# Re-pipelining the first layer's attention loop: half of each strip's scores and masking move one strip earlier, across the Activation, Vector and Tensor streams

A Trainium2 kernel in raw Bass, reviewed for correctness before it was run.

## The reference

~~~python
import numpy as np
import jax
import jax.numpy as jnp
def _softmax(x, axis=-1):
    return jax.nn.softmax(x, axis=axis)
def _gelu(x):
    return jax.nn.gelu(x, approximate=True)
def _silu(x):
    return jax.nn.silu(x)
def _sigmoid(x):
    return jax.nn.sigmoid(x)
def _layernorm(x, axis=-1, eps=1e-05):
    m = jnp.mean(x, axis=axis, keepdims=True)
    v = jnp.var(x, axis=axis, keepdims=True)
    return (x - m) / jnp.sqrt(v + eps)
def _scatter_add(tgt, idx, src, axis=0):
    return tgt.at[idx].add(src)
def _segment_sum(src, seg, n):
    return jax.ops.segment_sum(src, seg, n)
kernel_name = 'mk_adj_preln_d2_adj_r2_84d26c'
def setup_inputs(seed: int=0):
    np.random.seed(seed)
    _w = jnp.asarray
    def _rec_inputs():
        import jax
        import jax.numpy as jnp
        _gk = jax.random.key(seed)
        x = -0.0005207 + 1.001 * jax.random.normal(jax.random.fold_in(_gk, 1), (4096, 128), jnp.float32)
        _a = jax.random.bernoulli(jax.random.fold_in(_gk, 2), 0.00195312, (4096, 4096))
        _a = jnp.logical_or(_a, jnp.swapaxes(_a, -1, -2))
        _a = jnp.logical_or(_a, jnp.eye(4096, dtype=bool))
        adj = _a.astype(jnp.int32)
        return (x, adj)
    x, adj = _rec_inputs()
    def _L0_gnn_setup():
        import math
        import jax, jax.numpy as jnp
        import numpy as np
        N = 4096
        F_IN = 128
        F_OUT = 128
        key = jax.random.key(seed)
        ks = jax.random.split(key, 9)
        s = 1.0 / math.sqrt(F_IN)
        return {'x': jax.random.normal(ks[0], (N, F_IN), dtype=jnp.float32), 'adj': jax.random.randint(ks[1], (N, N), 0, 2, dtype=jnp.int32), 'Wq': jax.random.uniform(ks[2], (F_OUT, F_IN), jnp.float32, -s, s), 'bq': jax.random.uniform(ks[3], (F_OUT,), jnp.float32, -s, s), 'Wk': jax.random.uniform(ks[4], (F_OUT, F_IN), jnp.float32, -s, s), 'bk': jax.random.uniform(ks[5], (F_OUT,), jnp.float32, -s, s), 'Wv': jax.random.uniform(ks[6], (F_OUT, F_IN), jnp.float32, -s, s), 'bv': jax.random.uniform(ks[7], (F_OUT,), jnp.float32, -s, s)}
    _L0_gnn_all = _L0_gnn_setup()
    _L0_gnn_in = {k: v for k, v in _L0_gnn_all.items() if k in ('Wq', 'bq', 'Wk', 'bk', 'Wv', 'bv')}
    del _L0_gnn_all
    def _L1_gnn_setup():
        import jax, jax.numpy as jnp
        import numpy as np
        NEG_INF = -9000000000000000.0
        key = jax.random.key(seed)
        k1, k2, k3, k4 = jax.random.split(key, 4)
        N, F = (4096, 128)
        node = jax.random.normal(k1, (N, F), dtype=jnp.float32)
        adj = jax.random.randint(k2, (N, N), 0, 2, dtype=jnp.int32)
        W = jax.random.normal(k3, (F, F), dtype=jnp.float32) * (1.0 / np.sqrt(F))
        a = jax.random.normal(k4, (2 * F, 1), dtype=jnp.float32) * (1.0 / np.sqrt(F))
        return {'node': node, 'adj': adj, 'W': W, 'a': a}
    _L1_gnn_all = _L1_gnn_setup()
    _L1_gnn_in = {k: v for k, v in _L1_gnn_all.items() if k in ('W', 'a')}
    del _L1_gnn_all
    return {'x': x, 'adj': adj, 'L0_gnn_Wq': _L0_gnn_in['Wq'], 'L0_gnn_bq': _L0_gnn_in['bq'], 'L0_gnn_Wk': _L0_gnn_in['Wk'], 'L0_gnn_bk': _L0_gnn_in['bk'], 'L0_gnn_Wv': _L0_gnn_in['Wv'], 'L0_gnn_bv': _L0_gnn_in['bv'], 'L1_gnn_W': _L1_gnn_in['W'], 'L1_gnn_a': _L1_gnn_in['a']}
def reference(x, adj, L0_gnn_Wq, L0_gnn_bq, L0_gnn_Wk, L0_gnn_bk, L0_gnn_Wv, L0_gnn_bv, L1_gnn_W, L1_gnn_a):
    import jax
    import jax.numpy as jnp
    def _L0_gnn_ref(x, adj, Wq, bq, Wk, bk, Wv, bv):
        import math
        import jax, jax.numpy as jnp
        import numpy as np
        N = 4096
        F_IN = 128
        F_OUT = 128
        q = x @ Wq.T + bq
        k = x @ Wk.T + bk
        v = x @ Wv.T + bv
        d = q.shape[-1]
        scores = q @ k.T / jnp.sqrt(jnp.asarray(d, q.dtype))
        neg = jnp.asarray(-9000000000000000.0, scores.dtype)
        scores = jnp.where(adj > 0, scores, neg)
        attention = jax.nn.softmax(scores, axis=-1)
        att = attention @ v
        return jax.nn.elu(att)
    def _L1_gnn_ref(node, adj, W, a):
        import jax, jax.numpy as jnp
        import numpy as np
        NEG_INF = -9000000000000000.0
        h = node @ W
        Fdim = W.shape[0]
        s1 = h @ a[:Fdim, 0]
        s2 = h @ a[Fdim:, 0]
        e = jax.nn.leaky_relu(s1[:, None] + s2[None, :], negative_slope=0.01)
        e = jnp.where(adj > 0, e, jnp.float32(NEG_INF))
        att = jax.nn.softmax(e, axis=1)
        return h + att @ node
    h = jnp.maximum(_layernorm(x, axis=-1), 0.0)
    x = x + _L0_gnn_ref(h, adj, L0_gnn_Wq, L0_gnn_bq, L0_gnn_Wk, L0_gnn_bk, L0_gnn_Wv, L0_gnn_bv)
    h = jnp.maximum(_layernorm(x, axis=-1), 0.0)
    x = x + _L1_gnn_ref(h, adj, L1_gnn_W, L1_gnn_a)
    return x
_drawn_inputs = setup_inputs
def setup_inputs(seed=0):
    import zlib
    import numpy as np
    out = dict(_drawn_inputs(seed))
    spreads = {}
    factors = {'L0_gnn_Wq': 5.81, 'L0_gnn_bq': 8.0, 'L0_gnn_Wk': 5.347, 'L0_gnn_bk': 8.0}
    for name, (base, spread) in spreads.items():
        noise = np.random.default_rng([zlib.crc32(name.encode()), seed]).standard_normal(out[name].shape)
        drawn = base * np.exp(spread * noise) if base else spread * noise
        out[name] = jnp.asarray(drawn.astype(out[name].dtype))
    for name, factor in factors.items():
        out[name] = (out[name] * factor).astype(out[name].dtype)
    return out
~~~

## The kernel before

This version passed the check below.

Parts that the change does not touch are left out, as marked.

~~~python
from contextlib import ExitStack
import concourse.bass as bass
from concourse import mybir
DT = mybir.dt
F32, F32R, BF16, FP8, I32, U32, U8 = DT.float32, DT.float32r, DT.bfloat16, DT.float8e4, DT.int32, DT.uint32, DT.uint8
ALU = mybir.AluOpType
ACT = mybir.ActivationFunctionType
AX = mybir.AxisListType
N = 4096
D = 128
T = N // D
NC = T // 4
PART = 1024
NP = N // PART
NEG = -9000000000000000.0
LEAK = 0.01
EPS = 1e-5
LOWEST = -3.4028235e38
BYTE = 8
SAFE = 40.0
class Steps:
    def __init__(self, eng, sem, base=0):
        self.eng, self.sem, self.base, self.n = eng, sem, base, 0
    def mark(self, ins):
        self.n += 1
        ins.then_inc(self.sem, 1)
    def wait(self):
        self.eng.wait_ge(self.sem, self.base + self.n)
    def do(self, ins):
        self.mark(ins)
        self.wait()
def wait(eng, sem, value):
    if not isinstance(value, int) or value > 0:
        eng.wait_ge(sem, value)
# ... lines 35 to 38 left out
def norm_and_project(nc, tag, ident, x_sb, stat, xc, sq, hT, weights, jobs, before=None, sems=None):
    sems = {} if sems is None else sems
    def sem(name):
        sems[name] = ctx.enter_context(nc.semaphore(f"{tag}_{name}"))
        return sems[name]
    with ExitStack() as ctx:
# ... lines 45 to 49 left out
        pt = [ctx.enter_context(nc.psum_tensor(f"{tag}_pt{i}", [D, 512], F32)) for i in range(2)]
        pp = [ctx.enter_context(nc.psum_tensor(f"{tag}_pp{i}", [D, 512], F32)) for i in range(2)]
# ... lines 52 to 138 left out
def build(nc, x, adj, wq, bq, wk, bk, wv, bv, w1, a1, out):
# ... lines 140 to 142 left out
    mask_dram = nc.dram_tensor("mask_words_dram", (NC, 4, D, NC, D), U32).ap()
    with ExitStack() as whole:
        def sb(ctx, name, shape, dt):
            return ctx.enter_context(nc.sbuf_tensor(name, shape, dt))
        def pb(ctx, name, shape, dt=F32):
            return ctx.enter_context(nc.psum_tensor(name, shape, dt))
        def sem(name):
            return whole.enter_context(nc.semaphore(name))
# ... lines 151 to 162 left out
        neg_max = sb(whole, "neg_max", [D, 4], F32)
        row_sum = sb(whole, "row_sum", [D, 4, NP], F32)
        pool_gate = sb(whole, "pool_gate", [D, 5], F32)
        gate = sb(whole, "gate", [D, 4 * NP], F32)
        inv_sum = sb(whole, "inv_sum", [D, 2], F32)
        const_ready, loaded, x_in = sem("const_ready"), sem("weights_loaded"), [sem(f"x_in{c}") for c in range(NC)]
        turn_done, turn_read = sem("weight_turned"), sem("turned_copied")
        scaled = sem("wq_scaled")
        with ExitStack() as first:
# ... lines 172 to 176 left out
            with ExitStack() as c1:
# ... lines 178 to 198 left out
                def scale_q(dve, steps):
                    dve.wait_ge(loaded, 16 * len(loads))
                    nc.vector.tensor_scalar(raw[0][:], raw[0][:], float(D) ** -0.5, None, ALU.mult).then_inc(scaled, 1)
                    nc.vector.tensor_scalar(bias[:, 2:3], bias[:, 0:1], float(D) ** -0.5, None, ALU.mult).then_inc(scaled, 1)
                def copy_turned(dve, steps):
                    dve.wait_ge(turn_done, 1)
# ... lines 205 to 218 left out
                def q_product(ps, c):
                    return nc.tensor.matmul(ps[:], turned[0][:], hT[:, cols(c)], start=True, stop=True)
                def q_high(ps, c):
                    return nc.scalar.activation(q_hi[:, cols(c)].bitcast(F32R), ps[:], ACT.Identity, bias=bias[:, 2:3])
# ... lines 223 to 225 left out
                def k_product(ps, c):
                    return nc.tensor.matmul(ps[:], turned[1][:], hT[:, cols(c)], start=True, stop=True)
                def k_high(ps, c):
                    return nc.scalar.activation(k_hi[:, cols(c)], ps[:], ACT.Identity, bias=bias[:, 1:2])
# ... lines 230 to 232 left out
                def v_product(ps, c):
                    for b in range(4):
                        o = ps[:, D * b:D * b + D]
                        nc.tensor.matmul(o, ones_row[:], bv_row[:], start=True, stop=False)
                        last = nc.tensor.matmul(o, hT[:, 512 * c + D * b:512 * c + D * b + D], turned[2][:],
                                                start=False, stop=True)
                    return last
                def v_high(ps, c):
# ... lines 241 to 244 left out
                norm_and_project(nc, "first", ident, x_sb, stat, xc, sq, hT,
# ... lines 246 to 248 left out
                                 before=x_in)
            adj_in, mask_ready = [sem("adj_in_even"), sem("adj_in_odd")], sem("mask_ready")
            q_ready, s_ready, masked = sem("q_strip_ready"), sem("scores_ready"), sem("scores_masked")
            max_ready, exp_done, split_done = sem("max_ready"), sem("exp_done"), sem("split_done")
            t_done, pT_ready, pv_done = sem("p_transposed"), sem("pT_ready"), sem("pv_done")
            acc_out, att_ready, att_exp_ready, epi_done = (
                sem("acc_out"), sem("att_ready"), sem("att_exp_ready"), sem("epilogue_done"))
# ... lines 256 to 259 left out
            STEPS = 5
            with ExitStack() as c2:
                scores = [sb(c2, f"scores{i}", [D, N], F32) for i in range(2)]
                mask = sb(c2, "mask_neg", [D, N], BF16)
                adj_sb = [sb(c2, f"adj_sb{i}", [D, N], I32) for i in range(2)]
                pT = [sb(c2, f"pT{i}", [D, 512], F32) for i in range(4)]
                q_strip = [sb(c2, f"q_strip{i}", [D, 2, D], F32R) for i in range(2)]
                acc_sb = sb(c2, "acc_sb", [D, 2, D], F32)
                att = sb(c2, "att", [D, D], F32)
                att_exp = sb(c2, "att_exp", [D, D], F32)
                att_elu = sb(c2, "att_elu", [D, D], F32)
                ps_s = [pb(c2, f"ps_s{i}", [D, PART]) for i in range(2)]
                ps_t = [pb(c2, f"ps_t{i}", [D, 512]) for i in range(2)]
                ps_a = pb(c2, "ps_acc", [D, 2, D])
                mask_bytes = [sb(c2, f"mask_bytes{i}", [D, N], U8) for i in range(2)]
                mask_words = sb(c2, "mask_words", [D, NC, D], U32)
                ps_m = pb(c2, "ps_mask", [D, 512])
                block = c2.enter_context(nc.Block())
                def all_periods(eng, period):
                    for b in range(4):
                        period(0, b, True)
                    with eng.Fori(1, NC - 1) as c:
                        for b in range(4):
                            period(c, b, True)
                    for b in range(4):
                        period(NC - 1, b, b < 3)
                @block.sync
                def _(sp):
                    def load(c, b):
                        wait(sp, mask_ready, 4 * c + b - 1)
                        wait(sp, bytes_ready, 4 * c + b - 1)
                        sp.dma_start(adj_sb[b % 2][:], adj_tiles[c, b]).then_inc(adj_in[b % 2], 16)
                    def store(c, b):
                        sp.wait_ge(m_words, 2 * (4 * c + b) + 2)
                        sp.dma_start(mask_dram[c, b], mask_words[:]).then_inc(m_stored, 16)
                    load(0, 0)
                    load(0, 1)
                    load(0, 2)
                    store(0, 0)
                    load(0, 3)
                    store(0, 1)
                    with sp.Fori(1, NC) as c:
                        for b in range(4):
                            load(c, b)
                            store(c - 1 if b < 2 else c, (b + 2) % 4)
                    store(NC - 1, 2)
                    store(NC - 1, 3)
                    sp.wait_ge(m_stored, 16 * T)
                @block.gpsimd
                def _(pool):
                    nc.gpsimd.memset(pool_gate[:, 0:1], 0.0).then_inc(gate_ready, 1)
                    pool.wait_ge(gate_ready, 1)
                    def make_bytes(c, b):
                        s = 4 * c + b
                        pool.wait_ge(adj_in[b % 2], 32 * c + 16 * (b // 2 + 1))
                        wait(pool, m_turned, 2 * s - 2)
                        if not isinstance(s, int):
                            nc.gpsimd.tensor_tensor(pool_gate[:, 1 + b:2 + b], pool_gate[:, 0:1], pool_gate[:, 0:1], ALU.add)
                        nc.gpsimd.tensor_scalar(mask_bytes[b % 2][:], adj_sb[b % 2][:], 0.0, None, ALU.is_gt).then_inc(bytes_ready, 1)
                    for b in range(4):
                        make_bytes(0, b)
                    with pool.Fori(1, NC) as c:
                        for b in range(4):
                            make_bytes(c, b)
                @block.scalar
                def _(act):
                    def copy_q(t, par, n):
                        src = bass.ds(t * D, D) if not isinstance(t, int) else slice(t * D, t * D + D)
                        nc.scalar.activation(q_strip[par][:, 0, :], q_hi[:, src], ACT.Copy).then_inc(q_ready, 1)
                        nc.scalar.activation(q_strip[par][:, 1, :], q_lo[:, src], ACT.Copy).then_inc(q_ready, 1)
                    def exps(n, bn, k):
                        if k == 0:
                            act.wait_ge(max_ready, n + 1)
                        sc = scores[bn % 2][:, PART * k:PART * k + PART]
                        nc.scalar.activation(sc, sc, ACT.Exp, bias=neg_max[:, bn:bn + 1],
                                             accum_out=row_sum[:, bn, k:k + 1]).then_inc(exp_done, 1)
                    def copy_pT(s, j):
                        act.wait_ge(t_done, 8 * s + j + 1)
                        wait(act, pv_done, 8 * s + j - 3)
                        nc.scalar.activation(pT[j % 4][:], ps_t[j % 2][:], ACT.Copy).then_inc(pT_ready, 1)
                    def acc_copy(s):
                        act.wait_ge(pv_done, 8 * s + 8)
                        wait(act, att_ready, s)
                        nc.scalar.activation(acc_sb[:], ps_a[:], ACT.Copy).then_inc(acc_out, 1)
                    def elu_exp(s):
                        act.wait_ge(att_ready, s + 1)
                        wait(act, epi_done, s)
                        nc.scalar.activation(att_exp[:], att[:], ACT.Exp).then_inc(att_exp_ready, 1)
                    copy_q(0, 0, 0)
                    copy_q(1, 1, 1)
                    for k in range(NP):
                        exps(0, 0, k)
                    def period(c, b, more):
                        s, bn = 4 * c + b, (b + 1) % 4
                        first = isinstance(c, int) and c == 0 and b == 0
                        if not first:
                            acc_copy(s - 1)
                        for j in range(4):
                            copy_pT(s, j)
                        for j in range(4):
                            if more:
                                exps(s + 1, bn, j)
                            copy_pT(s, 4 + j)
                        if not first:
                            elu_exp(s - 1)
                        if more and not (isinstance(c, int) and c == NC - 1 and b >= 2):
                            act.wait_ge(s_ready, 4 * s + 4)
                            copy_q(s + 2, b % 2, None)
                    all_periods(act, period)
                    acc_copy(T - 1)
                    elu_exp(T - 1)
                @block.vector
                def _(dve):
                    def make_mask(c, b, s):
                        dve.wait_ge(adj_in[b % 2], 16 * (s // 2 + 1) if isinstance(s, int) else 32 * c + 16 * (b // 2 + 1))
                        src = adj_sb[b % 2][:].rearrange("p (c w b) -> p c b w", w=D, b=4)
                        nc.vector.tensor_scalar(mask[:].rearrange("p (c b w) -> p c b w", w=D, b=4), src,
                                                0.0, NEG, ALU.is_le, ALU.mult).then_inc(mask_ready, 1)
                    def add_mask(n, bn, between=None):
                        dve.wait_ge(mask_ready, n + 1)
                        wait(dve, t_done, 8 * n - 8)
                        for k in range(NP):
                            dve.wait_ge(s_ready, 4 * n + k + 1)
                            nc.vector.memset(gate[:, NP * bn + k:NP * bn + k + 1], 0.0)
                            part = slice(PART * k, PART * k + PART)
                            nc.vector.tensor_tensor_reduce(
                                out=scores[bn % 2][:, part], in0=ps_s[k % 2][:], in1=mask[:, part], scale=1.0,
                                scalar=LOWEST, op0=ALU.add, op1=ALU.max, accum_out=row_max[:, bn, k:k + 1]).then_inc(masked, 1)
                            if between and k == 2:
                                between()
                        dve.wait_ge(masked, 4 * n + 4)
                        nc.vector.tensor_reduce(out=neg_max[:, bn:bn + 1], in_=row_max[:, bn, :], axis=AX.X,
                                                op=ALU.max, negate=True).then_inc(max_ready, 1)
                    def split(n, bn):
                        for k in range(NP):
                            dve.wait_ge(exp_done, 4 * n + k + 1)
                            sc = scores[bn % 2][:, PART * k:PART * k + PART]
                            nc.vector.tensor_tensor(low_half(sc), sc, high_half(sc), ALU.subtract).then_inc(split_done, 1)
                    def normalise(s, b):
                        steps = Steps(dve, own, STEPS * s)
                        steps.do(nc.vector.tensor_reduce(out=inv_sum[:, 0:1], in_=row_sum[:, b, :], axis=AX.X, op=ALU.add))
                        steps.do(nc.vector.reciprocal(inv_sum[:, 1:2], inv_sum[:, 0:1]))
                        dve.wait_ge(acc_out, s + 1)
                        wait(dve, att_exp_ready, s)
                        steps.do(nc.vector.tensor_tensor(acc_sb[:, 0, :], acc_sb[:, 0, :], acc_sb[:, 1, :], ALU.add))
                        nc.vector.tensor_scalar(att[:], acc_sb[:, 0, :], inv_sum[:, 1:2], None, ALU.mult).then_inc(att_ready, 1)
                        return steps
                    def add_elu(s, steps):
                        dve.wait_ge(att_exp_ready, s + 1)
                        steps.do(nc.vector.tensor_scalar(att_exp[:], att_exp[:], 1.0, -1.0, ALU.min, ALU.add))
                        steps.do(nc.vector.scalar_tensor_tensor(out=att_elu[:], in0=att[:], scalar=0.0, in1=att_exp[:],
                                                                op0=ALU.max, op1=ALU.add))
                        xs = x_sb[:, s, :] if isinstance(s, int) else x_sb[:, bass.ds(s, 1), :].rearrange("p o f -> p (o f)")
                        nc.vector.tensor_tensor(xs, xs, att_elu[:], ALU.add).then_inc(epi_done, 1)
                    def mask_out(s, h):
                        dve.wait_ge(m_turned, 2 * s + h + 1)
                        if h == 0:
                            wait(dve, m_stored, 16 * s)
                        nc.vector.tensor_scalar(mask_words[:, 4 * h:4 * h + 4, :], ps_m[:].bitcast(U32).rearrange("p (c i) -> p c i", i=D),
                                                3, None, ALU.logical_shift_left).then_inc(m_words, 1)
                    make_mask(0, 0, 0)
                    add_mask(0, 0)
                    split(0, 0)
                    make_mask(0, 1, 1)
                    def period(c, b, more):
                        s, bn = 4 * c + b, (b + 1) % 4
                        first = isinstance(c, int) and c == 0 and b == 0
                        if more:
                            add_mask(s + 1, bn, lambda: mask_out(s, 0))
                        else:
                            mask_out(s, 0)
                        mask_out(s, 1)
                        if not first:
                            steps = normalise(s - 1, (b + 3) % 4)
                        if more:
                            split(s + 1, bn)
                            if not (isinstance(c, int) and c == NC - 1 and b >= 2):
                                dve.wait_ge(masked, 4 * s + 8)
                                make_mask(c + (b + 2) // 4, (b + 2) % 4, s + 2)
                        if not first:
                            add_elu(s - 1, steps)
                    all_periods(dve, period)
                    steps = normalise(T - 1, 3)
                    add_elu(T - 1, steps)
                @block.tensor
                def _(pe):
                    def make_scores(n, bn, k):
                        if k == 0:
                            pe.wait_ge(q_ready, 2 * n + 2)
                        wait(pe, masked, 4 * n + k - 1)
                        q = q_strip[bn % 2]
                        for h in range(2):
                            col = slice(PART * k + 512 * h, PART * k + 512 * h + 512)
                            o = ps_s[k % 2][:, 512 * h:512 * h + 512]
                            nc.tensor.matmul(o, q[:, 0, :], k_hi[:, col], start=True, stop=False)
                            nc.tensor.matmul(o, q[:, 0, :], k_lo[:, col], start=False, stop=False)
                            last = nc.tensor.matmul(o, q[:, 1, :], k_hi[:, col], start=False, stop=True)
                        last.then_inc(s_ready, 1)
                    def transpose(s, b, j):
                        if j % 2 == 0:
                            pe.wait_ge(split_done, 4 * s + j // 2 + 1)
                        wait(pe, pT_ready, 8 * s + j - 1)
                        for i in range(4):
                            col = 512 * j + D * i
                            last = nc.tensor.transpose(ps_t[j % 2][:, D * i:D * i + D], scores[b % 2][:, col:col + D], ident[:])
                        last.then_inc(t_done, 1)
                    def times_v(s, j):
                        pe.wait_ge(pT_ready, 8 * s + j + 1)
                        if j == 0:
                            wait(pe, acc_out, s)
                        for i in range(4):
                            words = pT[j % 4][:, D * i:D * i + D]
                            t = 4 * j + i
                            nc.tensor.matmul(ps_a[:], high_half(words), v_parts[:, t, :, :], start=(t == 0), stop=False)
                            last = nc.tensor.matmul(ps_a[:, 0, :], low_half(words), v_parts[:, t, 0, :], start=False,
                                                    stop=(t == T - 1))
                        last.then_inc(pv_done, 1)
                    for k in range(NP):
                        make_scores(0, 0, k)
                    def turn_mask(s, b, h):
                        if h == 0:
                            pe.wait_ge(bytes_ready, s + 1)
                        wait(pe, m_words, 2 * s + h)
                        words = mask_bytes[b % 2][:].bitcast(F32)
                        for i in range(4):
                            col = 512 * h + D * i
                            last = nc.tensor.transpose(ps_m[:, D * i:D * i + D], words[:, col:col + D], ident[:])
                        last.then_inc(m_turned, 1)
                    def period(c, b, more):
                        s, bn = 4 * c + b, (b + 1) % 4
                        parts = [lambda k=k: make_scores(s + 1, bn, k) for k in range(NP)] if more else []
                        for _ in range(2):
                            if parts:
                                parts.pop(0)()
                        for j in range(NC):
                            transpose(s, b, j)
                            if parts:
                                parts.pop(0)()
                            if j >= 2:
                                times_v(s, j - 2)
                            if j in (1, 4):
                                turn_mask(s, b, j // 4)
                        times_v(s, NC - 2)
                        times_v(s, NC - 1)
                    all_periods(pe, period)
        with ExitStack() as second:
            h_sb = sb(second, "h_sb", [D, T, D], F32)
            s_col = sb(second, "s_col", [D, T, 2], F32)
            w_col = sb(second, "w_col", [D, 2, T], F32)
            s1_row = sb(second, "s1_row", [D, N], F32)
            s2_row = sb(second, "s2_row", [D, N], F32)
            v1 = [sb(second, f"v1_{i}", [D, T, 2, D + 1], BF16) for i in range(2)]
            h_sum = sb(second, "h_sum", [D, D], F32)
            top = sb(second, "top", [D, 2], F32)
            top_turned = sb(second, "top_turned", [2, 1], F32)
            top_diag = sb(second, "top_diag", [2, 2], F32)
            flag = sb(second, "flag", [D, 1], I32)
            safe_f = sb(second, "safe_f", [D, 1], F32)
            with ExitStack() as c3:
                sq2 = sb(c3, "sq2", [D, T, D], F32)
                hT2 = sb(c3, "hT2", [D, N], F32)
                weighted = [sb(c3, f"weighted{i}", [D, 4, D], F32) for i in range(2)]
# ... lines 522 to 529 left out
                def project_a(pe):
                    nc.tensor.matmul(pw2[:, 0:2], turned[3][:], a_cols[:], start=True, stop=True).then_inc(wa_done, 1)
                    pe.wait_ge(wa_ready, 1)
                def copy_wa(dve, steps):
# ... lines 534 to 540 left out
                def s_product(ps, c):
                    for b in range(4):
                        last = nc.tensor.matmul(ps[:, 2 * b:2 * b + 2], hT2[:, 512 * c + D * b:512 * c + D * b + D],
                                                wa[:], start=True, stop=True)
                    return last
                def s_weights(ps, c):
# ... lines 547 to 550 left out
                def weigh(ps, c):
                    for i in range(2):
                        w = w_col[:, i, 4 * c:4 * c + 4]
                        if c and i == 0:
                            nc.vector.wait_ge(lows_done, c)
                        last = nc.vector.tensor_tensor(weighted[i][:], chunk(h_sb, c), w.unsqueeze(2).to_broadcast([D, 4, D]), ALU.mult)
                    return last
                def s1_product(ps, c):
                    return nc.tensor.matmul(ps[:], raw[0][:], hT2[:, 512 * c:512 * c + 512], start=True, stop=True)
                def s1_copy(ps, c):
                    return nc.scalar.activation(s1_row[:, 512 * c:512 * c + 512], ps[:], ACT.Copy)
# ... lines 562 to 565 left out
                def s2_product(ps, c):
                    return nc.tensor.matmul(ps[:], wa_rep[:], hT2[:, 512 * c:512 * c + 512], start=True, stop=True)
                def s2_copy(ps, c):
                    nc.scalar.activation(s2_row[:, 512 * c:512 * c + 512], ps[:], ACT.Copy)
# ... lines 570 to 586 left out
                def hw_product(ps, c):
                    for b in range(4):
                        nc.tensor.matmul(ph[:], ones[:], h_sb[:, 4 * c + b, :], start=(c + b == 0), stop=(c == NC - 1 and b == 3))
                    for b in range(4):
                        last = nc.tensor.matmul(ps[:, D * b:D * b + D], hT2[:, 512 * c + D * b:512 * c + D * b + D],
                                                raw[3][:], start=True, stop=True)
                    return last
                def hw_copy(ps, c):
# ... lines 595 to 597 left out
                def find_top(dve, steps):
                    nc.vector.tensor_copy(h_sum[:], ph[:])
                    nc.vector.tensor_reduce(out=top[:, 0:1], in_=s_col[:, :, 1], axis=AX.X, op=ALU.max)
                    nc.vector.tensor_reduce(out=top[:, 1:2], in_=s_col[:], axis=AX.XY, op=ALU.max,
                                            apply_absolute_value=True).then_inc(top_ready, 1)
                    dve.wait_ge(top_t, 1)
                    steps.do(nc.vector.tensor_reduce(out=top_turned[:], in_=pw2[0:2, 0:D], axis=AX.X, op=ALU.max))
                    nc.vector.tensor_scalar(top_diag[:], ident[0:2, 0:2], top_turned[:], None, ALU.mult).then_inc(top_d, 1)
                    dve.wait_ge(top_b, 1)
                    steps.do(nc.vector.tensor_copy(top[:], pw2[:, 0:2]))
                    steps.do(nc.vector.tensor_scalar(flag[:], top[:, 1:2], SAFE, None, ALU.is_le))
                def spread_top(pe):
                    pe.wait_ge(top_ready, 1)
                    nc.tensor.transpose(pw2[0:2, 0:D], top[:], ident[:]).then_inc(top_t, 1)
                    pe.wait_ge(top_d, 1)
                    nc.tensor.matmul(pw2[:, 0:2], ones[0:2, :], top_diag[:], start=True, stop=True).then_inc(top_b, 1)
                second_sems = {}
                norm_and_project(nc, "second", ident, x_sb, stat, h_sb, sq2, hT2,
# ... lines 616 to 628 left out
            with ExitStack() as c4:
# ... lines 630 to 651 left out
                F_STEPS = 6
                G_STEPS = 5
# ... lines 654 to 668 left out
                def _(sp):
                    def fast(sp):
                        def load(g, par):
                            wait(sp, strip_done, 4 * g - 4)
                            src = mask_dram[g].rearrange("t w c i -> w t c i")
                            sp.dma_start(lower[par][:].rearrange("w (t c i) -> w t c i", t=4, c=NC), src).then_inc(words_in[par], 16)
                        def store(g, b):
                            sp.wait_ge(epi2, 4 * g + b + 1)
                            sp.dma_start(out_tiles[g, b], res[b % 2][:]).then_inc(stored[b % 2], 16)
                        load(0, 0)
                        load(1, 1)
                        def body(g, par, more=True):
                            for b in range(3):
                                store(g, b)
# ... lines 683 to 694 left out
                    def general(sp):
                        def strip(c, b):
                            s = 4 * c + b
                            wait(sp, g_mask, s)
                            sp.dma_start(adj_g, adj_tiles[c, b]).then_inc(g_adj, 16)
                            sp.wait_ge(g_out, s + 1)
# ... lines 701 to 709 left out
                def _(dve):
                    def fast(dve):
# ... lines 712 to 720 left out
                        first_steps = steps.n
                        def cut(g, par):
                            wait(dve, strip_done, 4 * g - 4)
                            b8 = upper[par][:].bitcast(U8).rearrange("w (t c i b) -> w t c i b", t=4, c=NC, b=4)
                            src = (s1_row[:, 512 * g:512 * g + 512] if isinstance(g, int) else
# ... lines 726 to 732 left out
                            dve.wait_ge(cut_done, 2 * g + 1)
                            dve.wait_ge(words_in[par], 16 * (g // 2 + 1) if isinstance(g, int) else 8 * g + (16 if par == 0 else 8))
                            nc.vector.tensor_tensor(upper[par][:], upper[par][:], lower[par][:], ALU.bitwise_and).then_inc(cut_done, 1)
                            dve.wait_ge(cut_done, 2 * g + 2)
                            nc.vector.tensor_tensor(lower[par][:], lower[par][:], upper[par][:], ALU.bitwise_xor).then_inc(parts_ready, 1)
                        def result(g, par, b):
                            s = 4 * g + b
                            steps = Steps(dve, own2, first_steps + F_STEPS * s)
# ... lines 741 to 750 left out
                            assert steps.n == F_STEPS
                            wait(dve, stored[b % 2], 32 * g + 16 * (b // 2))
                            nc.vector.scalar_tensor_tensor(out=res[b % 2][:], in0=numer[:], scalar=recip[:], in1=tile_of(x_sb, s),
                                                           op0=ALU.mult, op1=ALU.add).then_inc(epi2, 1)
                        cut(0, 0)
                        def body(g, par, more=True):
                            if more:
                                cut(g + 1, 1 - par)
# ... lines 759 to 767 left out
                    def general(dve):
                        dve.wait_ge(g_high, 1)
                        nc.vector.tensor_tensor(h_parts[:, :, 1, :], h_sb[:], h_parts[:, :, 0, :], ALU.subtract)
                        def strip(s):
# ... lines 772 to 774 left out
                            nc.vector.tensor_scalar(mask_g.rearrange("p (c b w) -> p c b w", w=D, b=4), src,
                                                    0.0, NEG, ALU.is_le, ALU.mult).then_inc(g_mask, 1)
                            wait(dve, g_t, 8 * s)
                            s1 = s_col[:, s, 0:1] if isinstance(s, int) else s_col[:, bass.ds(s, 1), 0]
                            steps.do(nc.vector.tensor_scalar(scores, s2_row[:], s1, None, ALU.add))
# ... lines 780 to 789 left out
                            nc.vector.tensor_reduce(out=neg_max[:, 0:1], in_=row_max[:, 0, :], axis=AX.X, op=ALU.max,
                                                    negate=True).then_inc(g_max, 1)
                            dve.wait_ge(g_exp, s + 1)
                            nc.vector.tensor_tensor(low_half(scores), scores, high_half(scores), ALU.subtract).then_inc(g_split, 1)
                            steps.do(nc.vector.reciprocal(inv_sum[:, 1:2], row_sum[:, 0, 0:1]))
                            dve.wait_ge(g_acc, s + 1)
                            wait(dve, g_stored, 16 * s)
                            acc = sums[0]
                            steps.do(nc.vector.tensor_tensor(numer[:], acc[:, 0, 0, 0:D], acc[:, 0, 1, 0:D], ALU.add))
# ... lines 799 to 806 left out
                def _(act):
                    def fast(act):
                        act.wait_ge(prep_exp, 1)
                        nc.scalar.activation(ac[:], ac[:], ACT.Exp).then_inc(ac_ready, 1)
                        act.wait_ge(ac_ready, 1)
                        def copy_sums(g, par):
                            for b in range(4):
                                s = 4 * g + b
                                act.wait_ge(strip_done, s + 1)
                                wait(act, epi2, s - 7)
                                for k in range(2):
                                    w = ac[:, k, s:s + 1] if isinstance(s, int) else ac[:, k, bass.ds(s, 1)]
# ... lines 819 to 821 left out
                    def general(act):
                        nc.scalar.activation(h_parts[:, :, 0, :], h_sb[:], ACT.Copy).then_inc(g_high, 1)
                        def strip(s):
# ... lines 825 to 827 left out
                            for j in range(NC):
                                act.wait_ge(g_t, 8 * s + j + 1)
                                wait(act, g_pv, 8 * s + j - 1)
                                nc.scalar.activation(pT_g[j % 2], ps_t[j % 2][:], ACT.Copy).then_inc(g_pT, 1)
                            act.wait_ge(g_pv, 8 * s + 8)
                            wait(act, g_out, s)
                            nc.scalar.activation(sums[0][:, 0, :, 0:D], ps_a[:], ACT.Copy).then_inc(g_acc, 1)
                        strip(0)
# ... lines 836 to 839 left out
                def _(pe):
                    def fast(pe):
                        def body(g, par):
                            pe.wait_ge(parts_ready, g + 1)
                            for b in range(4):
                                s = 4 * g + b
                                wait(pe, sums_out, s - 1)
                                if not isinstance(s, int):
                                    nc.tensor.matmul(ps_t[0][:, 0:1], v1[0][:, 0, 0, 0:D], v1[0][:, 0, 0, 0:1], start=True, stop=True)
# ... lines 849 to 855 left out
                    def general(pe):
                        def strip(s):
                            pe.wait_ge(g_split, s + 1)
                            wait(pe, g_acc, s)
                            for j in range(NC + 1):
                                if j < NC:
                                    wait(pe, g_pT, 8 * s + j - 1)
                                    for i in range(4):
                                        col = 512 * j + D * i
# ... lines 865 to 879 left out
_INS = ['x', 'adj', 'L0_gnn_Wq', 'L0_gnn_bq', 'L0_gnn_Wk', 'L0_gnn_bk', 'L0_gnn_Wv', 'L0_gnn_bv', 'L1_gnn_W', 'L1_gnn_a']
def kernel(**inputs):
# ... lines 882 to 886 left out
    for name in _INS:
        a = _np.ascontiguousarray(inputs[name])
        arrays[f"in_{name}"] = a
        args.append(nc.dram_tensor(f"in_{name}", a.shape, mybir.dt.from_np(a.dtype), kind="ExternalInput").ap())
    out = nc.dram_tensor("out_0", (N, D), F32, kind="ExternalOutput").ap()
# ... lines 892 to 894 left out
~~~

## The change

The rewrite deepens the software pipeline over the 32 row strips of the first layer. During strip s the tensor engine finishes score parts 2 and 3 of strip s+1 and already computes parts 0 and 1 of strip s+2. The vector engine masks those two parts as soon as the matching transposes of strip s have freed that half of the score buffer. The boolean `more` becomes a count `ahead` (2, 1 or 0) so the last two strips drain correctly. On the scalar engine, the query copy moves to the front of the period and the exponentials interleave with earlier probability copies.

~~~diff
--- before.py
+++ after.py
@@ -276,14 +276,14 @@
                 ps_m = pb(c2, "ps_mask", [D, 512])
                 block = c2.enter_context(nc.Block())
                 def all_periods(eng, period):
                     for b in range(4):
-                        period(0, b, True)
+                        period(0, b, 2)
                     with eng.Fori(1, NC - 1) as c:
                         for b in range(4):
-                            period(c, b, True)
+                            period(c, b, 2)
                     for b in range(4):
-                        period(NC - 1, b, b < 3)
+                        period(NC - 1, b, min(3 - b, 2))
                 @block.sync
                 def _(sp):
                     def load(c, b):
                         wait(sp, mask_ready, 4 * c + b - 1)
@@ -322,9 +322,9 @@
                         for b in range(4):
                             make_bytes(c, b)
                 @block.scalar
                 def _(act):
-                    def copy_q(t, par, n):
+                    def copy_q(t, par):
                         src = bass.ds(t * D, D) if not isinstance(t, int) else slice(t * D, t * D + D)
                         nc.scalar.activation(q_strip[par][:, 0, :], q_hi[:, src], ACT.Copy).then_inc(q_ready, 1)
                         nc.scalar.activation(q_strip[par][:, 1, :], q_lo[:, src], ACT.Copy).then_inc(q_ready, 1)
                     def exps(n, bn, k):
@@ -344,28 +344,30 @@
                     def elu_exp(s):
                         act.wait_ge(att_ready, s + 1)
                         wait(act, epi_done, s)
                         nc.scalar.activation(att_exp[:], att[:], ACT.Exp).then_inc(att_exp_ready, 1)
-                    copy_q(0, 0, 0)
-                    copy_q(1, 1, 1)
+                    copy_q(0, 0)
+                    copy_q(1, 1)
                     for k in range(NP):
                         exps(0, 0, k)
-                    def period(c, b, more):
+                    def period(c, b, ahead):
                         s, bn = 4 * c + b, (b + 1) % 4
                         first = isinstance(c, int) and c == 0 and b == 0
                         if not first:
                             acc_copy(s - 1)
+                        if ahead == 2:
+                            act.wait_ge(s_ready, 4 * s + 4)
+                            copy_q(s + 2, b % 2)
+                        copy_pT(s, 0)
+                        copy_pT(s, 1)
                         for j in range(4):
-                            copy_pT(s, j)
-                        for j in range(4):
-                            if more:
+                            if ahead:
                                 exps(s + 1, bn, j)
-                            copy_pT(s, 4 + j)
+                            copy_pT(s, 2 + j)
                         if not first:
                             elu_exp(s - 1)
-                        if more and not (isinstance(c, int) and c == NC - 1 and b >= 2):
-                            act.wait_ge(s_ready, 4 * s + 4)
-                            copy_q(s + 2, b % 2, None)
+                        copy_pT(s, 6)
+                        copy_pT(s, 7)
                     all_periods(act, period)
                     acc_copy(T - 1)
                     elu_exp(T - 1)
                 @block.vector
@@ -374,20 +376,20 @@
                         dve.wait_ge(adj_in[b % 2], 16 * (s // 2 + 1) if isinstance(s, int) else 32 * c + 16 * (b // 2 + 1))
                         src = adj_sb[b % 2][:].rearrange("p (c w b) -> p c b w", w=D, b=4)
                         nc.vector.tensor_scalar(mask[:].rearrange("p (c b w) -> p c b w", w=D, b=4), src,
                                                 0.0, NEG, ALU.is_le, ALU.mult).then_inc(mask_ready, 1)
-                    def add_mask(n, bn, between=None):
-                        dve.wait_ge(mask_ready, n + 1)
-                        wait(dve, t_done, 8 * n - 8)
-                        for k in range(NP):
+                    def add_mask(n, bn, ks):
+                        if ks[0] == 0:
+                            dve.wait_ge(mask_ready, n + 1)
+                        for k in ks:
+                            wait(dve, t_done, 8 * (n - 2) + 2 * k + 2)
                             dve.wait_ge(s_ready, 4 * n + k + 1)
                             nc.vector.memset(gate[:, NP * bn + k:NP * bn + k + 1], 0.0)
                             part = slice(PART * k, PART * k + PART)
                             nc.vector.tensor_tensor_reduce(
                                 out=scores[bn % 2][:, part], in0=ps_s[k % 2][:], in1=mask[:, part], scale=1.0,
                                 scalar=LOWEST, op0=ALU.add, op1=ALU.max, accum_out=row_max[:, bn, k:k + 1]).then_inc(masked, 1)
-                            if between and k == 2:
-                                between()
+                    def find_max(n, bn):
                         dve.wait_ge(masked, 4 * n + 4)
                         nc.vector.tensor_reduce(out=neg_max[:, bn:bn + 1], in_=row_max[:, bn, :], axis=AX.X,
                                                 op=ALU.max, negate=True).then_inc(max_ready, 1)
                     def split(n, bn):
@@ -417,26 +419,28 @@
                             wait(dve, m_stored, 16 * s)
                         nc.vector.tensor_scalar(mask_words[:, 4 * h:4 * h + 4, :], ps_m[:].bitcast(U32).rearrange("p (c i) -> p c i", i=D),
                                                 3, None, ALU.logical_shift_left).then_inc(m_words, 1)
                     make_mask(0, 0, 0)
-                    add_mask(0, 0)
+                    add_mask(0, 0, (0, 1, 2, 3))
+                    find_max(0, 0)
+                    make_mask(0, 1, 1)
+                    add_mask(1, 1, (0, 1))
                     split(0, 0)
-                    make_mask(0, 1, 1)
-                    def period(c, b, more):
+                    def period(c, b, ahead):
                         s, bn = 4 * c + b, (b + 1) % 4
                         first = isinstance(c, int) and c == 0 and b == 0
-                        if more:
-                            add_mask(s + 1, bn, lambda: mask_out(s, 0))
-                        else:
-                            mask_out(s, 0)
-                        mask_out(s, 1)
+                        if ahead:
+                            add_mask(s + 1, bn, (2, 3))
+                            find_max(s + 1, bn)
+                        mask_out(s, 0)
                         if not first:
                             steps = normalise(s - 1, (b + 3) % 4)
-                        if more:
+                        if ahead == 2:
+                            make_mask(c + (b + 2) // 4, (b + 2) % 4, s + 2)
+                            add_mask(s + 2, (b + 2) % 4, (0, 1))
+                        mask_out(s, 1)
+                        if ahead:
                             split(s + 1, bn)
-                            if not (isinstance(c, int) and c == NC - 1 and b >= 2):
-                                dve.wait_ge(masked, 4 * s + 8)
-                                make_mask(c + (b + 2) // 4, (b + 2) % 4, s + 2)
                         if not first:
                             add_elu(s - 1, steps)
                     all_periods(dve, period)
                     steps = normalise(T - 1, 3)
@@ -475,8 +479,10 @@
                                                     stop=(t == T - 1))
                         last.then_inc(pv_done, 1)
                     for k in range(NP):
                         make_scores(0, 0, k)
+                    make_scores(1, 1, 0)
+                    make_scores(1, 1, 1)
                     def turn_mask(s, b, h):
                         if h == 0:
                             pe.wait_ge(bytes_ready, s + 1)
                         wait(pe, m_words, 2 * s + h)
@@ -484,24 +490,35 @@
                         for i in range(4):
                             col = 512 * h + D * i
                             last = nc.tensor.transpose(ps_m[:, D * i:D * i + D], words[:, col:col + D], ident[:])
                         last.then_inc(m_turned, 1)
-                    def period(c, b, more):
+                    def period(c, b, ahead):
                         s, bn = 4 * c + b, (b + 1) % 4
-                        parts = [lambda k=k: make_scores(s + 1, bn, k) for k in range(NP)] if more else []
-                        for _ in range(2):
-                            if parts:
-                                parts.pop(0)()
-                        for j in range(NC):
-                            transpose(s, b, j)
-                            if parts:
-                                parts.pop(0)()
-                            if j >= 2:
-                                times_v(s, j - 2)
-                            if j in (1, 4):
-                                turn_mask(s, b, j // 4)
-                        times_v(s, NC - 2)
-                        times_v(s, NC - 1)
+                        if ahead:
+                            make_scores(s + 1, bn, 2)
+                        transpose(s, b, 0)
+                        if ahead:
+                            make_scores(s + 1, bn, 3)
+                        transpose(s, b, 1)
+                        turn_mask(s, b, 0)
+                        transpose(s, b, 2)
+                        times_v(s, 0)
+                        transpose(s, b, 3)
+                        times_v(s, 1)
+                        if ahead == 2:
+                            make_scores(s + 2, (b + 2) % 4, 0)
+                        transpose(s, b, 4)
+                        times_v(s, 2)
+                        if ahead == 2:
+                            make_scores(s + 2, (b + 2) % 4, 1)
+                        transpose(s, b, 5)
+                        times_v(s, 3)
+                        turn_mask(s, b, 1)
+                        transpose(s, b, 6)
+                        times_v(s, 4)
+                        transpose(s, b, 7)
+                        for j in range(5, NC):
+                            times_v(s, j)
                     all_periods(pe, period)
         with ExitStack() as second:
             h_sb = sb(second, "h_sb", [D, T, D], F32)
             s_col = sb(second, "s_col", [D, T, 2], F32)
~~~

## The check

The check is the build for the chip, then a run in the instruction-level simulator with its race detector on. The run must end, and the outputs must be finite and agree with the reference within bounds. The ways it can end:

A. it passes
B. a data race: two accesses to the same memory (SBUF, PSUM or DRAM) that nothing orders, a PSUM bank conflict among them
C. a semaphore race: a wait that different increments can meet, or an increment or clear that is not ordered with a wait and can change what the wait sees
D. deadlock or hang: instructions wait on each other for ever, whether the build finds the cycle, the simulator stops, or the run times out
E. NaN or inf turns up in an output or on the way
F. wrong values: finite, but they differ from the reference by more than the check allows
G. a read of memory that was never written or still holds another tile's data, or an access out of bounds
H. the build refuses the kernel: no space, an operand or instruction that the hardware rules do not allow, or a check of the builder such as low-precision accumulation
I. the chip stops the program with an error

## The review, before the run

Notation: s is the current strip, and period s is the body each engine runs for it.

**Score buffers, the riskiest reuse.** `scores[s%2]` now takes parts 0 and 1 of strip s+2 while strip s is still being transposed. The guard is `wait(dve, t_done, 8 * (n - 2) + 2 * k + 2)`. With n = s+2 it asks for 8s+2 at k=0 and 8s+4 at k=1. Part k covers columns 1024k to 1024k+1023, which transposes j=2k and 2k+1 read, and those bring `t_done` to exactly 8s+2k+2. Transposes 4 to 7 read columns from 2048 up, so they are disjoint. Parts 2 and 3 wait for 8s+6 and 8s+8 one period later. `find_max` comes after all four, so the in-place `exps` inherits the order through `max_ready`. For n=0 and n=1 the value is never positive and the wait is rightly skipped.

**Score PSUM.** `wait(pe, masked, 4 * n + k - 1)` means the part two before has been read. The part order 0..3 of n, then 0, 1 of n+1, is the same on PE and DVE. MS(s+2,0) needs 4s+7, which add_mask(s+1,2) at the head of DVE period s supplies.

**Single `mask` buffer.** `make_mask(s+2)` lost its own `masked` wait, but `find_max(s+1)` ran `dve.wait_ge(masked, 4 * n + 4)`, value 4s+8, just before on the same stream. The prologue has the same order. Only the (0, 1) half waits on `mask_ready`; the (2, 3) half follows it on the same engine.

**Query strips.** `copy_q(s + 2, b % 2)` waits for `s_ready` 4s+4, so every matmul of strip s has read that buffer. MS(s,3) is in PE period s-1, so the earlier position does not block. `q_ready` reaches 2(s+2)+2 as MS(s+2,0) asks.

**Deadlock, the least trusted place.**
- PE T(s,4) needs `pT_ready` 8s+3, hence copy_pT(s,2), hence exps(s+1,0), hence find_max(s+1), hence MS(s+1,3). That last one sits before T(s,1).
- DVE add_mask(s+2,1) needs MS(s+2,1), which follows V(s,2) and asks for `masked` 4s+8. DVE produced that before `find_max`.
- TM(s,1) needs `m_words` 2s+1 from mask_out(s,0), whose own waits are for TM(s,0) and store(s-1) only.
- copy_pT(s,6) follows elu_exp(s-1), which needs normalise(s-1). DVE reaches that without needing any later PE step of the period.
- make_mask(s+2) needs load(s+2), queued behind store(s-1), which needs `m_words` 2s from DVE period s-1. For s=0, load(2) precedes store(0).
- split(s+1) needs exps(s+1,3), which needs copy_pT(s,4) and nothing later on DVE.

No cycle is found.

**Drain.** `min(3 - b, 2)` gives 2, 2, 1, 0 for strips 28 to 31. Strips 30 and 31 are thus started by 28 and 29, strip 30 finishes 31, and strip 31 starts nothing. Totals are unchanged: `s_ready` and `masked` 128, `q_ready` 64, `mask_ready` 32, `m_words` 64.

**Checked and safe.**
- `ps_t`, `pT` and `ps_a`: guards unchanged; all eight `times_v` calls occur in order, so the start and stop flags hold.
- `ps_m`: TM and mask_out still alternate through `m_turned` and `m_words`.
- `row_max`, `neg_max`, `row_sum`, `gate`: four strip slots, and each earlier user is four strips old and ordered through `exp_done`.
- `acc_sb`, `att`, `att_exp`: waits unchanged; the `own` sequence is still three steps then two.
- `adj_sb`, `mask_bytes`, `mask_words`: load and store waits unchanged; each in-flight DMA is waited for before the next increment of its semaphore.
- Register waits inside `Fori` have forms already used, and each `tensor_tensor_reduce` keeps its `gate` memset.
- Numerics: the same operations on the same operands per strip.

A 92%, B 2.5%, C 0.5%, D 2.5%, E 0.3%, F 0.7%, G 0.5%, H 0.8%, I 0.2%

Forecast: A

## The result

The version passed the check.

## Why

The run passed with the race detector on, so the detector found no changed overlap unordered and no wait was left unmet. No run with a part left out is shown. The slips named below are read from the code (not run).

**Score buffer halves.** During period s, DVE writes parts 0 and 1 of strip s+2 into `scores[s%2]`, which PE is still transposing. The guard is `wait(dve, t_done, 8 * (n - 2) + 2 * k + 2)`. With n = s+2 it asks for 8s+2 at k=0 and 8s+4 at k=1. Part k covers the columns that transposes 2k and 2k+1 read, and those raise `t_done` to exactly these values. A count lower by one would not cover transpose 2k+1. In this order the next wait, on `s_ready`, covers it too: `make_scores(s+2,0)` follows transpose 3 on PE, where by the Trainium skill's PSUM page matmuls complete in program order.

**The single mask tile.** `make_mask(s+2)` lost its own wait on `masked`. The wait now comes from `find_max(s+1)`, earlier on the same stream: `dve.wait_ge(masked, 4 * n + 4)` is 4s+8, after the last reader of the old mask. With `make_mask` placed above `find_max`, no wait would show that the reduction of part 3 had finished reading the mask before it is rewritten; the order of the Vector stream alone would stand between them.

**Score PSUM.** `wait(pe, masked, 4 * n + k - 1)` counts parts in the order 0 to 3 of each strip. PE emits (s+1,2), (s+1,3), (s+2,0), (s+2,1), and DVE reads in that order. The count still means that the previous user of `ps_s[k % 2]` was read. If one engine had changed the order, the count would have stood for the wrong part.

**Query strip.** `act.wait_ge(s_ready, 4 * s + 4)` precedes `copy_q(s + 2, b % 2)`, so all four score parts of strip s have read the buffer. The last is `make_scores(s,3)`, in PE period s-1 (in the PE prologue for s = 0), so the wait is met although it now stands early in the ACT period.

**Progress.**
- On DVE, `make_mask(s+2)` now stands before `mask_out(s,1)`. It needs load(s+2), and on SP each load(t) precedes store(t-2). So load(s+2) stands behind store(s-1), which asks for `m_words` 2s, already given in DVE period s-1. With SP's pair swapped, load(s+2) would stand behind store(s), which asks for 2s+2. That needs `mask_out(s,1)`, which stands after `make_mask(s+2)` on DVE: a cycle.
- On PE, `make_scores(s+2,1)` stands before transpose 5 and asks for `masked` 4s+8. DVE gives that in `add_mask(s + 1, bn, (2, 3))`, first in its period, with nothing from later in PE period s needed.
- On ACT, `elu_exp(s-1)` stands before `copy_pT(s,6)` and asks for `att_ready` s, from `normalise(s-1)`. On DVE that follows `add_mask(s + 1, bn, (2, 3))` and `find_max(s + 1, bn)`, which need no PE step after `make_scores(s+1,3)`, and `mask_out(s,0)`, which needs `turn_mask(s,0)`, ahead of transpose 2 on PE, and the store of strip s-1.
- `mask_out(s,1)` needs `turn_mask(s,1)`, which follows `times_v(s,3)` and so `copy_pT(s,3)`. That needs `exps(s+1,1)`, and `find_max(s+1)` has already released it.

**First and last strips.** The prologue issues parts 0 and 1 of strip 1 on PE and masks them on DVE, which is what period 0 assumes. `min(3 - b, 2)` gives 2, 2, 1, 0 for strips 28 to 31. The scores of strip 31 are begun in period 29 and finished in period 30. Left at 2 for strip 30, the code would index strip 32.

**Numerics.** Each strip keeps the same operations on the same operands.

The pass does not show how close any wait came to being the last one met, nor whether the new order is faster.

## On a chip

The Trainium skill's VectorE page warns that dense completion increments from several engines can deadlock a trn2 chip, and this loop has such increments on Activation, Vector and Tensor; nothing shown says whether the simulator models that. No chip run and no timing is shown, so the speed of the new schedule is open too.

## The review in hindsight

The forecast was right. Two steps decided it: evaluating the new `t_done` guard at k=0 and k=1 against the columns each transpose reads, and tracing each moved wait back to a producer that does not depend on it. It also found the order that replaced the deleted `masked` wait, in `find_max` on the same stream.

One line is loose: it orders the reuse of `row_max`, `neg_max`, `row_sum` and `gate` all "through `exp_done`". For `row_sum` the last reader is `normalise(s-1)` on DVE and the next writer of that slot is `exps(s+3)` on ACT. What orders them is the wait on `max_ready`, raised by DVE after that normalise. The conclusion stands.

## What to carry to other kernels

When work of a later strip moves into an earlier period, recompute each reuse guard for the piece now being overwritten: in SBUF, match the semaphore count to the last reader of exactly those columns; in PSUM, to the last access to that bank and quadrant. When a wait is deleted, find the earlier wait on the same stream that now covers it. For every moved instruction that waits, place it in each engine's order and trace its producer back until nothing depends on the mover. Then count the prologue and the last trips by hand.
